# A change to a kernel

A Trainium2 kernel in raw Bass. Each change is traced through the code before it is run; then its result is given, and at the end why.

## The inputs

The reference program's inputs, by name, type and shape:

~~~text
L0_attn_x: float32 [2, 1024, 128]
L0_attn_Wq: float32 [128, 128]
L0_attn_bq: float32 [128]
L0_attn_Wk: float32 [128, 128]
L0_attn_bk: float32 [128]
L0_attn_Wv: float32 [128, 128]
L0_attn_bv: float32 [128]
L0_attn_Wm: float32 [128, 128]
L0_attn_bm: float32 [128]
L0_ffn_Wg: float32 [16, 128]
L0_ffn_We_gate: float32 [16, 64, 128]
L0_ffn_We_up: float32 [16, 64, 128]
L0_ffn_We_down: float32 [16, 128, 64]
L0_ffn_Ws_gate: float32 [256, 128]
L0_ffn_Ws_up: float32 [256, 128]
L0_ffn_Ws_down: float32 [128, 256]
L0_ffn_Wsg: float32 [1, 128]
~~~

## The kernel

This version passes the check below. Parts that the changes do not touch are left out, as marked.

~~~python
import concourse.bass as bass
from concourse import mybir
from contextlib import ExitStack
F32 = mybir.dt.float32
F32R = mybir.dt.float32r
BF16 = mybir.dt.bfloat16
U32 = mybir.dt.uint32
ALU = mybir.AluOpType
ACT = mybir.ActivationFunctionType
AX = mybir.AxisListType
P = 128
D = 128
B, S = 2, 1024
T = B * S
NT = T // P
CH = 512
TC = CH // P
NCH = T // CH
E, MH, SH = 16, 64, 256
EH = E * MH + SH
NF = EH // P
NR = E + 1
H, HS = 16, 8
SCALE = HS ** -0.5
NQ = 4
HQ = H // NQ
TB = S // P
CB = S // CH
ROWS = 9 * HS
SHIFT = ROWS
VC = HS + 1
EPS = 1e-5
BIG = -1e30
HALF0 = [(0, h, i, 0) for i in range(TC) for h in range(HQ)]
HALF1 = [(1, h, i, p) for i in range(TC) for h in range(HQ) for p in range(2)]
OLD = 5
TURNS = HALF0[:OLD] + ["max1"] + HALF0[OLD:] + HALF1[:2] + ["max0"] + HALF1[2:]
NTURN = len(TURNS)
UNITS = [(cc, j) for cc in range(CB) for j in range(TC * (cc + 1))]
NU = len(UNITS)
NN = B * NQ
def unit_shape(cc, j):
    q0 = max(CH * cc, P * j)
    return q0, CH * (cc + 1) - q0, P * j >= CH * cc
def turn_no(N, k):
    if N == NN:
        return NN * NTURN - 1
    return N * NTURN + k - (1 if N or k > OLD else 0)
def turns_at():
    def cost(turn):
        half, h, i, piece = (0, 0, 0, 0) if isinstance(turn, str) else turn
        return 150 + (CH if half > piece else (i + 1) * P)
    slots = [(u, h) for u in range(NU) for h in range(HQ)]
    share = [unit_shape(*UNITS[u])[1] + 100 for u, h in slots]
    total, all_turns = sum(share), sum(map(cost, TURNS))
    at, k, spent, time = {}, 0, 0, 0
    for slot, w in zip(slots, share):
        at[slot] = []
        time += w
        while k < NTURN and (spent + cost(TURNS[k]) / 2) * total <= time * all_turns:
            at[slot].append(k)
            spent += cost(TURNS[k])
            k += 1
    at[slots[-1]] += range(k, NTURN)
    return at
TURNS_AT = turns_at()
EARLY = TURNS.index("max0")
NPB = 3
NLAST = ((NN - 1) * NU + 1) * HQ
G_BANK, U_BANKS, C_BANK, EXTRA_BANK, Y_BANK, FRONT_BANK, SIDE_BANK = 0, (1, 2), 3, 4, 5, 6, 7
O_BANK, A_BANKS, ST_BANKS = 0, (1, 2, 3, 4), (5, 6, 7)
LAST_BANKS = (4, 6, 7, 5)
PROJ_BANKS = (1, 2, 3)
FRONT_BANK2 = 3
EARLY_KS = [k for k in range(EARLY) if k != OLD]
EARLY_TURNS = len(EARLY_KS)
def early_at():
    blocks = [(NCH - 2, 9)] + [(NCH - 1, f) for f in (0, 1, 2, 3, 4, 7, 8, 9)]
    return {(b, half): EARLY_KS[2 * i + half] for i, b in enumerate(blocks) for half in range(2)}
EARLY_AT = early_at()
TWO_FROM = 2 * 3
SECOND_Y = {(CB, 0): 0, (CB, 4): 1, (NCH - 1, 4): 2}
def st_bank(i):
    return ST_BANKS[i % len(ST_BANKS)] if i < NLAST else LAST_BANKS[(i - NLAST) % len(LAST_BANKS)]
def bank_of(a):
    if a < EARLY_TURNS:
        return FRONT_BANK if a > TWO_FROM and a % 2 else EXTRA_BANK
    return A_BANKS[a % len(A_BANKS)]
def turns_before(a):
    if a < EARLY_TURNS:
        return a - 1 if a > TWO_FROM else a
    return max(EARLY_TURNS, a - len(A_BANKS) + 1)
def macaron(nc, x_in, w_gate, w_up, w_down, w_route, Wq, bq, Wk, bk, Wv, bv, Wm, bm, out):
    ctx = ExitStack()
    with ctx:
        def sb(name, shape, dt=F32):
            return ctx.enter_context(nc.sbuf_tensor(name, shape, dt))
        def sem(name):
            return ctx.enter_context(nc.semaphore(name))
        x = sb("x", [P, NT, D])
        wgh = sb("wgh", [P, NF, P], F32R)
        wgl = sb("wgl", [P, NF, P], F32R)
        wuh = sb("wuh", [P, NF, P], F32R)
        wul = sb("wul", [P, NF, P], F32R)
# ... lines 105 to 109 left out
        wk = sb("wk", [P, P])
        wv = sb("wv", [P, P])
        wm = sb("wm", [P, P])
        bqk = sb("bqk", [P, 2])
        bqs = sb("bqs", [P, 1])
        bvc = sb("bvc", [P, 1])
        bmb = sb("bmb", [P, P])
        ident = sb("ident", [P, P])
        identb = sb("identb", [P, P], BF16)
        sel = sb("sel", [3 * NR, NF, P], BF16)
        iota_e = sb("iota_e", [P, E])
        neg_half = sb("neg_half", [P, TC])
        mask = sb("mask", [P, CH], BF16)
        st = sb("st", [P, 2, TC, 6])
        mv = sb("mv", [P, 2, TC, 2])
        ve = sb("ve", [P, 2, TC])
        rstd = sb("rstd", [P, 2, TC])
        xn = sb("xn", [P, 2, TC, D])
        xTh = sb("xTh", [P, 2, CH], F32R)
        xTl = sb("xTl", [P, 2, CH], F32R)
        xTa = sb("xTa", [P, CH])
        lgT = sb("lgT", [NR, CH])
        lg = sb("lg", [P, TC, NR])
        mx8 = sb("mx8", [P, TC, 8])
        ix8 = sb("ix8", [P, TC, 8], U32)
# ... lines 135 to 137 left out
        rw = sb("rw", [P, 3, TC])
        e1 = sb("e1", [P, TC, E])
        e2 = sb("e2", [P, TC, E])
        cf = sb("cf", [P, TC, NR])
        cr = sb("cr", [P, TC, NR])
        cp = sb("cp", [P, TC, 3, NR], BF16)
        cT = sb("cT", [3 * NR, 2, CH], BF16)
        Qs = sb("Qs", [P, NQ, CB, HQ, CH], BF16)
        Ks = sb("Ks", [P, NQ, CB, HQ, CH], BF16)
        pads = sb("pads", [P - ROWS, 2, CH], BF16)
        Vs = sb("Vs", [P, B, TB, H, VC])
        mmx = sb("mmx", [P, 2, 2, HQ, TC])
        m2 = sb("m2", [P, 2, HQ, TC, 2])
        srow = sb("srow", [HQ * TC, 2, 2, P], BF16)
        oT = sb("oT", [P, B, NQ, S])
        rec = sb("rec", [P, TC, H])
        at, atT = xn[:, 1, :, :], xTa
        pr = sb("pr", [P, NPB, HQ, CH])
        hh = sb("hh", [P, 2, CH], F32R)
        hl = sb("hl", [P, 2, CH], F32R)
        hid = pr[:].rearrange("p b h t -> p (b h) t")
        sg, su, hid_h, yT = hid[:, 0:2, :], hid[:, 2:5, :], hid[:, 5:7, :], hid[:, 7, :]
        spare0 = oT[:, 0, :, :].rearrange("p n t -> p (n t)")
        wg_in = spare0[:, 0:EH].rearrange("p (f q) -> p f q", q=P)
        wu_in = spare0[:, EH:2 * EH].rearrange("p (f q) -> p f q", q=P)
# ... lines 163 to 168 left out
        ps = ctx.enter_context(nc.psum_tensor("ps", [P, 8, CH], F32))
        parts = nc.dram_tensor("parts", [B, CB, NQ, 2, 3, HS, HQ, CH], BF16, kind="Internal").ap()
# ... lines 171 to 186 left out
        vstep = sem("vstep")
        out_stored = sem("out_stored")
        FFN_SEMS = ("ve_ready", "pow_done", "xn_ready", "xT_psum", "xTh_ready", "xTl_ready", "lgT_psum", "lgT_ready",
# ... lines 190 to 193 left out
        ffn_sems = [{n: sem(f"{n}{k}") for n in FFN_SEMS} for k in range(2)]
        bqs_ready = sem("bqs_ready")
        ve2_ready, pow2_done, xn2_ready = sem("ve2_ready"), sem("pow2_done"), sem("xn2_ready")
        xTa_psum, xTa_ready = sem("xTa_psum"), sem("xTa_ready")
        qk_psum, v_psum = sem("qk_psum"), sem("v_psum")
        qf_ready, part0_ready = sem("qf_ready"), sem("part0_ready")
        rest_ready = sem("rest_ready")
        part1_ready, part2_ready = sem("part1_ready"), sem("part2_ready")
        v_ready = sem("v_ready")
        parts_stored = sem("parts_stored")
        stack_loaded = [sem(f"stack_loaded{n}") for n in range(NQ)]
        shift_loaded = [sem(f"shift_loaded{h}") for h in range(2)]
        a_psum, a_done, max1_ready = sem("a_psum"), sem("a_done"), sem("max1_ready")
        st_psum, exp_done, p_masked, pv_done = sem("st_psum"), sem("exp_done"), sem("p_masked"), sem("pv_done")
        o_ready = sem("o_ready")
        ot_psum, at_done = sem("ot_psum"), sem("at_done")
        atT_psum, atT_ready = sem("atT_psum"), sem("atT_ready")
        mo_psum, xa_added = sem("mo_psum"), sem("xa_added")
        blk = ctx.enter_context(nc.Block())
        def ge(eng, s, v):
            if v > 0:
                eng.wait_ge(s, v)
        def xs(c):
            return x[:, c * TC:(c + 1) * TC, :]
        @blk.sync
        def _(sp):
# ... lines 220 to 232 left out
            sp.wait_ge(pads_done, 1)
            for stack, value in ((Qs, 0), (Ks, 1)):
                sp.dma_start(stack[ROWS:P, :, :, :, :].rearrange("r n c h t -> r (n c h) t"),
                             pads[:, value, :].unsqueeze(1).broadcast_to([P - ROWS, NQ * CB * HQ, CH])).then_inc(pads_loaded, 16)
            def store_parts(k):
                sp.wait_ge(part2_ready, k + 1)
                for n in range(NQ):
                    sp.dma_start(parts[k // CB, k % CB, n, :, :, :, :, :].rearrange("s a d h t -> (d h) (s a) t"),
                                 qp[k % 2][n * HQ * HS:(n + 1) * HQ * HS, :, :, :].rearrange("p s a t -> p (s a) t"))\
                        .then_inc(parts_stored, 16)
            def load_stack(b, n, chunks):
                for c in chunks:
                    def stacked(w, a0, a1):
                        return parts[b, c, n, w, a0:a1, :, :, :].rearrange("a d h t -> (a d) (h t)")
                    sp.dma_start(Ks[0:ROWS, n, c, :, :].rearrange("r h t -> r (h t)"),
                                 stacked(1, 0, 3).unsqueeze(0).broadcast_to([3, 3 * HS, HQ * CH])).then_inc(stack_loaded[n], 16)
                    for a in range(3):
                        sp.dma_start(Qs[a * 3 * HS:(a + 1) * 3 * HS, n, c, :, :].rearrange("r h t -> r (h t)"),
                                     stacked(0, a, a + 1).unsqueeze(0).broadcast_to([3, HS, HQ * CH])).then_inc(stack_loaded[n], 16)
                    if b and c == 0:
                        sp.dma_start(Qs[SHIFT:SHIFT + 2, n, :, :, :].rearrange("a c h t -> a (c h) t"),
                                     pads[0:2, 0, :].unsqueeze(1).broadcast_to([2, CB * HQ, CH])).then_inc(stack_loaded[n], 16)
            def load_shift(N, half):
                sp.wait_ge(a_done, (turn_no(N, TURNS.index("max0")) if half == 0 else turn_no(N + 1, OLD)) + 1)
                for part in range(2):
                    sp.dma_start(Qs[SHIFT + part:SHIFT + part + 1, N % NQ, half, :, :].rearrange("a h t -> a (h t)"),
                                 srow[:, half, part, :]).then_inc(shift_loaded[half], 16)
            store_parts(0)
            sp.wait_ge(parts_stored, NQ * 16)
# ... lines 262 to 286 left out
        def _(pool):
            done = [0]
            def step(ins):
                done[0] += 1
                ins.then_inc(const_step, 1)
                pool.wait_ge(const_step, done[0])
            def inv_sqrt(k, ready, done, n):
                pool.wait_ge(ready, n + 1)
                pool.tensor_tensor(rstd[:, k, :], ve[:, k, :], neg_half[:], ALU.pow).then_inc(done, 1)
            def front(s, c):
                inv_sqrt(0, s["ve_ready"], s["pow_done"], c)
            def side(c):
                inv_sqrt(1, ve2_ready, pow2_done, c)
# ... lines 300 to 304 left out
            front(s, 0)
            pool.iota(iota_e[:], pattern=[[1, E]], base=0, channel_multiplier=0, allow_small_or_imprecise_dtypes=True)\
                .then_inc(iota_done, 1)
            pool.memset(pads[:, 0, :], 0.0)
# ... lines 309 to 320 left out
            def low_h(s, g):
                if g < 0:
                    return
                pool.wait_ge(s["hh_ready"], g + 1)
                pool.tensor_tensor(hl[:, g % 2, :], hid_h[:, g % 2, :], hh[:, g % 2, :].bitcast(F32), ALU.subtract)\
                    .then_inc(s["hl_ready"], 1)
            def rest(k):
                pool.wait_ge(part0_ready, 2 * k + 2)
                pool.tensor_tensor(qr[k % 2], qf[k % 2], qp[k % 2][:, :, 0, :], ALU.subtract).then_inc(rest_ready, 1)
            def part2(k):
                pool.wait_ge(part1_ready, k + 1)
                pool.tensor_tensor(qp[k % 2][:, :, 2, :], qr[k % 2], qp[k % 2][:, :, 1, :], ALU.subtract).then_inc(part2_ready, 1)
            for c in range(NCH):
                for f in range(NF):
                    if c and f == 6:
                        side(c - 1)
                    low_h(s, c * NF + f - 2)
                    if f == 0 and c + 1 < NCH:
                        front(s, c + 1)
                    if c == 0 and f == 3:
                        pool.memset(Vs[:], 1.0).then_inc(vpads_done, 1)
                    if c == 0 and f == 6:
                        step(pool.memset(mask[:], 0.0))
                        last = mask[:, CH - P:CH]
                        pool.affine_select(out=last, in_=last, compare_op=ALU.is_ge, fill=BIG, base=0,
                                           pattern=[[-1, P]], channel_multiplier=1).then_inc(mask_done, 1)
            low_h(s, NCH * NF - 2)
            low_h(s, NCH * NF - 1)
            side(NCH - 1)
            rest(NCH - 2)
            part2(NCH - 2)
            rest(NCH - 1)
            part2(NCH - 1)
            for U in range(NN * NU):
                cc, j = UNITS[U % NU]
                if unit_shape(cc, j)[2]:
                    pool.wait_ge(exp_done, (U + 1) * HQ)
                    v = pr[:, U % NPB, :, 0:P]
                    pool.affine_select(out=v, in_=v, compare_op=ALU.is_ge, fill=0.0, base=0,
                                       pattern=[[0, HQ], [1, P]], channel_multiplier=-1).then_inc(p_masked, 1)
                if U == (NN - 1) * NU + 4:
                    front(ffn_sems[1], 0)
            s = ffn_sems[1]
            for c in range(NCH):
                for f in range(NF):
                    if f == 0 and c + 1 < NCH:
                        front(s, c + 1)
                    low_h(s, c * NF + f - 2)
# ... lines 369 to 371 left out
        def _(act):
            class Ffn:
                def __init__(self, s):
                    self.s = s
                def silu(self, c, f):
                    s, g = self.s, c * NF + f
                    act.wait_ge(s["g_psum"], g + 1)
                    ge(act, s["su_done"], g - 1)
                    act.activation(sg[:, f % 2, :], ps[:, G_BANK, :], ACT.Silu).then_inc(s["sg_ready"], 1)
                def evac_xT(self, c, bank=FRONT_BANK):
                    act.wait_ge(self.s["xT_psum"], c + 1)
                    act.activation(xTh[:, c % 2, :], ps[:, bank, :], ACT.Copy).then_inc(self.s["xTh_ready"], 1)
                def evac_lgT(self, c, bank=FRONT_BANK):
                    act.wait_ge(self.s["lgT_psum"], c + 1)
                    act.activation(lgT[:], ps[0:NR, bank, :], ACT.Copy).then_inc(self.s["lgT_ready"], 1)
                def tanh(self, c):
                    act.wait_ge(self.s["dz_ready"], c + 1)
                    act.activation(th[:], dz[:], ACT.Tanh, scale=0.5).then_inc(self.s["th_ready"], 1)
                def evac_cT(self, c, bank=FRONT_BANK):
                    act.wait_ge(self.s["cT_psum"], c + 1)
                    act.activation(cT[:, c % 2, :], ps[0:3 * NR, bank, 0:CH // 2].bitcast(BF16), ACT.Copy)\
                        .then_inc(self.s["cT_ready"], 1)
                def high_h(self, g):
                    if g < 0:
                        return
                    act.wait_ge(self.s["h_ready"], g + 1)
                    ge(act, self.s["h_used"], g - 1)
                    act.activation(hh[:, g % 2, :], hid_h[:, g % 2, :], ACT.Copy).then_inc(self.s["hh_ready"], 1)
                def evac_y(self, c):
                    act.wait_ge(self.s["h_used"], (c + 1) * NF)
                    ge(act, self.s["yb_psum"], c)
                    act.activation(yT, ps[:, Y_BANK, :], ACT.Copy).then_inc(self.s["yT_ready"], 1)
                def run(self, before, after, weights_out=False):
                    for c in range(NCH):
                        for f in range(NF):
                            if c and f == 3:
                                self.evac_y(c - 1)
                            if c + 1 < NCH:
                                if f == 3:
                                    self.evac_xT(c + 1)
                                if f == 5:
                                    self.evac_lgT(c + 1)
                            before(c, f)
                            if c or f:
                                self.silu(c, f)
                            if f == 1 and (c or not weights_out):
                                self.evac_cT(c)
                            self.high_h(c * NF + f - 2)
                            after(c, f)
                            if f == 7 and c + 1 < NCH:
                                self.tanh(c + 1)
                    self.high_h(NCH * NF - 2)
                    self.high_h(NCH * NF - 1)
                    self.evac_y(NCH - 1)
            def evac_xTa(k, bank=SIDE_BANK):
                act.wait_ge(xTa_psum, k + 1)
                ge(act, v_psum, k)
                act.activation(xTa[:], ps[:, bank, :], ACT.Copy).then_inc(xTa_ready, 1)
            def evac_qk(k, s):
                act.wait_ge(qk_psum, 2 * k + s + 1)
                ge(act, part2_ready, k - 1)
                bias, scale = (bqs[:, 0:1], SCALE) if s == 0 else (bqk[:, 1:2], 1.0)
                act.activation(qf[k % 2][:, s, :], ps[:, SIDE_BANK, :], ACT.Identity, bias=bias, scale=scale).then_inc(qf_ready, 1)
            def evac_v(k):
                act.wait_ge(v_psum, k + 1)
                j = (k % CB) * TC
                if k == 0:
                    act.wait_ge(vpads_done, 1)
                act.activation(Vs[:, k // CB, j:j + TC, :, 0:HS],
                               ps[:, SIDE_BANK, :].rearrange("p (t h d) -> p t h d", h=H, d=HS), ACT.Copy).then_inc(v_ready, 1)
            def part0(k, s):
                act.wait_ge(qf_ready, 2 * k + s + 1)
                ge(act, parts_stored, (k - 1) * NQ * 16)
                act.activation(qp[k % 2][:, s, 0, :], qf[k % 2][:, s, :], ACT.Copy).then_inc(part0_ready, 1)
            def part1(k):
                act.wait_ge(rest_ready, k + 1)
                act.activation(qp[k % 2][:, :, 1, :], qr[k % 2], ACT.Copy).then_inc(part1_ready, 1)
# ... lines 449 to 466 left out
            def evac_o(K):
                N, cc = K // 2, K % 2
                act.wait_ge(pv_done, N * NU + (TC if cc == 0 else NU))
                if K == 0:
                    act.wait_ge(parts_stored, NCH * NQ * 16)
                act.activation(oT[:, N // NQ, N % NQ, cc * CH:(cc + 1) * CH], ps[:, O_BANK, :], ACT.Copy)\
                    .then_inc(o_ready, 1)
            def evac_atT(k, bank):
                act.wait_ge(atT_psum, k + 1)
                ge(act, mo_psum, k)
                act.activation(atT[:], ps[:, bank, :], ACT.Identity, bias=bvc[:, 0:1]).then_inc(atT_ready, 1)
            def side1(c, f):
                if f == 7 and c < CB:
                    evac_atT(CB + c, SIDE_BANK)
            def high(w, src, loaded):
                act.wait_ge(loaded, 16)
                act.activation(w, src, ACT.Copy).then_inc(high_parts, 1)
# ... lines 484 to 538 left out
        def _(pe):
            class Ffn:
                def __init__(self, s):
                    self.s = s
                def product(self, dst, high, low, c):
                    pe.matmul(dst, high, xTh[:, c % 2, :], start=True, stop=False)
                    pe.matmul(dst, high, xTl[:, c % 2, :], start=False, stop=False)
                    return pe.matmul(dst, low, xTh[:, c % 2, :], start=False, stop=True)
                def turn_x(self, c, bank=FRONT_BANK):
                    pe.wait_ge(self.s["xn_ready"], c + 1)
                    for t in range(TC):
                        ins = pe.transpose(ps[:, bank, t * P:(t + 1) * P], xn[:, 0, t, :], ident[:])
                    ins.then_inc(self.s["xT_psum"], 1)
                def logits(self, c, bank=FRONT_BANK):
                    pe.wait_ge(self.s["xTl_ready"], c + 1)
                    self.product(ps[0:NR, bank, :], wrh[:], wrl[:], c).then_inc(self.s["lgT_psum"], 1)
                def turn_logits(self, c, bank=FRONT_BANK):
                    pe.wait_ge(self.s["lgT_ready"], c + 1)
                    for t in range(TC):
                        ins = pe.transpose(ps[:, bank, t * NR:(t + 1) * NR], lgT[:, t * P:(t + 1) * P], ident[0:NR, 0:NR])
                    ins.then_inc(self.s["lg_psum"], 1)
                def turn_weights(self, c, bank=FRONT_BANK):
                    pe.wait_ge(self.s["cp_ready"], c + 1)
                    for t in range(TC):
                        ins = pe.transpose(ps[0:3 * NR, bank, 0:CH // 2].bitcast(BF16)[:, t * P:(t + 1) * P],
                                           cp[:, t, :, :].rearrange("p a r -> p (a r)"), identb[:])
                    ins.then_inc(self.s["cT_psum"], 1)
                def up(self, c, f, between=lambda: None):
                    s, g = self.s, c * NF + f
                    ge(pe, s["sg_ready"], g)
                    self.product(ps[:, G_BANK, :], wgh[:, f, :], wgl[:, f, :], c).then_inc(s["g_psum"], 1)
                    between()
                    ge(pe, s["su_done"], g - 1)
                    self.product(ps[:, U_BANKS[f % 2], :], wuh[:, f, :], wul[:, f, :], c).then_inc(s["u_psum"], 1)
# ... lines 573 to 595 left out
                def turn_y(self, c, bank=SIDE_BANK):
                    pe.wait_ge(self.s["yT_ready"], c + 1)
                    for t in range(TC):
                        ins = pe.transpose(ps[:, bank, t * P:(t + 1) * P], yT[:, t * P:(t + 1) * P], ident[:])
                    ins.then_inc(self.s["yb_psum"], 1)
                def run(self, early, after, weights_turned=False):
                    for c in range(NCH):
                        for f in range(NF):
                            early(c, f, 0)
                            if f == 1 and (c or not weights_turned):
                                self.up(c, f, lambda: self.turn_weights(c))
                            elif c or f:
                                self.up(c, f)
                            early(c, f, 1)
                            self.weights(c * NF + f - 1)
                            self.down(c * NF + f - 3)
                            if c + 1 < NCH:
                                if f == 2:
                                    self.turn_x(c + 1)
                                if f == 4:
                                    self.logits(c + 1)
                                if f == 5:
                                    self.turn_logits(c + 1)
                            after(c, f)
                    self.weights(NCH * NF - 1)
                    for g in range(NCH * NF - 3, NCH * NF):
                        self.down(g)
                        after(NCH, g - NCH * NF)
            first, second = Ffn(ffn_sems[0]), Ffn(ffn_sems[1])
            def turn_xa(k, bank=SIDE_BANK):
                pe.wait_ge(xn2_ready, k + 1)
                for t in range(TC):
                    ins = pe.transpose(ps[:, bank, t * P:(t + 1) * P], xn[:, 1, t, :], ident[:])
                ins.then_inc(xTa_psum, 1)
            def project_qk(k, s):
                if s == 0:
                    pe.wait_ge(xTa_ready, k + 1)
                else:
                    pe.wait_ge(qf_ready, 2 * k + 1)
                pe.matmul(ps[:, SIDE_BANK, :], (wq, wk)[s][:], xTa[:], start=True, stop=True).then_inc(qk_psum, 1)
            def project_v(k):
                pe.wait_ge(qf_ready, 2 * k + 2)
                for t in range(TC):
                    ins = pe.matmul(ps[:, SIDE_BANK, t * P:(t + 1) * P], xTa[:, t * P:(t + 1) * P], wv[:],
                                    start=True, stop=True)
                ins.then_inc(v_psum, 1)
            def side0(c, f):
                if c == NCH:
                    if f == -3:
                        pe.wait_ge(first.s["h_ready"], NCH * NF)
                        a_turn(0, EARLY)
                        a_turn(0, EARLY + 1)
                    else:
                        a_turn(0, EARLY + 4 + f)
                    return
                if c >= 2:
                    if f == 0:
                        project_qk(c - 2, 1)
                    if f == 1:
                        project_v(c - 2)
                if c >= 1:
                    if f == 4:
                        ge(pe, v_ready, c - 1)
                        first.turn_y(c - 1)
                    if f == 8:
                        turn_xa(c - 1)
                    if f == 9:
                        project_qk(c - 1, 0)
            def a_turn(N, k):
                n, a = N % NQ, turn_no(N, k)
                if k == 0:
                    pe.wait_ge(stack_loaded[n], (4 if N == 0 else 8 if N < NQ else 17) * 16)
                    if N == 0:
                        pe.wait_ge(pads_loaded, 2 * 16)
                if N == 0 and TURNS[k] == HALF1[0]:
                    pe.wait_ge(stack_loaded[0], 8 * 16)
                bank, turn = bank_of(a), TURNS[k]
                ge(pe, a_done, turns_before(a))
                if turn == "max0" or turn == "max1":
                    if turn == "max0":
                        half, M = 0, N
                        pe.wait_ge(a_done, turn_no(N, TURNS.index(HALF0[-1])) + 1)
                    else:
                        half, M = 1, N - 1
                        pe.wait_ge(max1_ready, M + 1)
                    pe.transpose(ps[0:HQ * TC, bank, 0:P],
                                 mmx[:, M % 2, half, :, :].rearrange("p h i -> p (h i)"), ident[:]).then_inc(a_psum, 1)
                    return
                half, h, i, piece = turn
                w = CH if half > piece else (i + 1) * P
                pe.matmul(ps[:, bank, 0:w], Qs[:, n, half, h, i * P:(i + 1) * P], Ks[:, n, piece, h, 0:w],
                          start=True, stop=True).then_inc(a_psum, 1)
            def early(c, f, half):
                if ((c, f), half) in EARLY_AT:
                    a_turn(0, EARLY_AT[(c, f), half])
            def scores_t(U, h):
                N, (cc, j) = U // NU, UNITS[U % NU]
                n, i = N % NQ, U * HQ + h
                ge(pe, exp_done, i + 1 - len(ST_BANKS if i < NLAST else LAST_BANKS))
                if h == 0 and j == 0:
                    pe.wait_ge(shift_loaded[cc], (N + 1) * 2 * 16)
                w = unit_shape(cc, j)[1]
                if i == NLAST:
                    pe.wait_ge(a_done, turn_no(NN, OLD) + 1)
                pe.matmul(ps[:, st_bank(i), 0:w],
                          Ks[:, n, j // TC, h, (j % TC) * P:(j % TC + 1) * P],
                          Qs[:, n, cc, h, CH - w:CH], start=True, stop=True).then_inc(st_psum, 1)
            def pv(U):
                N, (cc, j) = U // NU, UNITS[U % NU]
                q0, w, diag = unit_shape(cc, j)
                pe.wait_ge(exp_done, (U + 1) * HQ)
                if diag:
                    pe.wait_ge(p_masked, N * TB + j + 1)
                if j == 0:
                    ge(pe, o_ready, 2 * N + cc)
                for h in range(HQ):
                    ins = pe.matmul(ps[32 * h:32 * h + VC, O_BANK, CH - w:CH], Vs[:, N // NQ, j, (N % NQ) * HQ + h, :],
                                    pr[:, U % NPB, h, 0:w], start=j == 0, stop=j == TC * (cc + 1) - 1,
                                    tile_position=(0, 32 * h))
                ins.then_inc(pv_done, 1)
            def turn_o(k, i, bank):
                for n in range(NQ):
                    t0 = (k % CB) * CH + i * P
                    ins = pe.transpose(ps[:, bank, n * P:(n + 1) * P], oT[:, k // CB, n, t0:t0 + P], ident[:])
                ins.then_inc(ot_psum, 1)
            def turn_at(k, bank):
                pe.wait_ge(at_done, (k + 1) * TC)
                for t in range(TC):
                    ins = pe.transpose(ps[:, bank, t * P:(t + 1) * P], at[:, t, :], ident[:])
                ins.then_inc(atT_psum, 1)
            def project_out(k, bank):
                pe.wait_ge(atT_ready, k + 1)
                for t in range(TC):
                    ins = pe.matmul(ps[:, bank, t * P:(t + 1) * P], atT[:, t * P:(t + 1) * P], wm[:], start=True, stop=True)
                ins.then_inc(mo_psum, 1)
            def side1(c, f):
                if c == NCH:
                    return
                k = CB + c
                if c < CB:
                    if f == 0:
                        pe.wait_ge(o_ready, 2 * NN)
                        ge(pe, xa_added, k if c else 0)
                        turn_o(k, 0, SIDE_BANK)
                        turn_o(k, 1, EXTRA_BANK)
                    if f in (2, 4):
                        pe.wait_ge(at_done, k * TC + f - 1)
# ... lines 743 to 747 left out
                if (c, f) in SECOND_Y:
                    if c == CB:
                        pe.wait_ge(xa_added, NCH)
                    ge(pe, second.s["y_added"], SECOND_Y[c, f])
                    second.turn_y(SECOND_Y[c, f])
            pe.wait_ge(ident_done, 1)
            first.turn_x(0)
            pe.wait_ge(wrl_ready, 1)
            first.logits(0)
            first.turn_logits(0)
            pe.wait_ge(low_parts, 2)
            first.up(0, 0)
            pe.wait_ge(sel_done, 1)
            pe.wait_ge(attn_w_loaded, 8 * 16)
            first.run(early, side0)
            first.turn_y(NCH - 1, FRONT_BANK)
            for k in range(EARLY + 4, NTURN):
                a_turn(0, k)
                if k == EARLY + 4:
                    project_qk(NCH - 2, 1)
                if k == EARLY + 6:
                    project_v(NCH - 2)
                if k == EARLY + 11:
                    turn_xa(NCH - 1, FRONT_BANK)
                if k == EARLY + 14:
                    pe.wait_ge(v_ready, NCH - 1)
                    project_qk(NCH - 1, 0)
                if k == EARLY + 17:
                    project_qk(NCH - 1, 1)
                if k == EARLY + 20:
                    project_v(NCH - 1)
            pe.wait_ge(v_ready, NCH)
            for U in range(NN * NU):
                N, u = U // NU, U % NU
                for h in range(HQ):
                    scores_t(U, h)
                    for k in TURNS_AT[u, h]:
                        if N + 1 < NN or k == OLD:
                            a_turn(N + 1, k)
                if U:
                    pv(U - 1)
                if N == NN - 1:
                    k = 0 if u < TC else 1
                    if u in (0, TC):
                        if k == 1:
                            pe.wait_ge(xa_added, 1)
                        for i in range(3):
                            turn_o(k, i, PROJ_BANKS[i])
                    if u in (1, TC + 1):
                        pe.wait_ge(at_done, k * TC + 1)
                        turn_o(k, 3, PROJ_BANKS[0])
                    if u in (2, TC + 2):
                        turn_at(k, PROJ_BANKS[1])
                    if u in (3, TC + 3):
                        project_out(k, PROJ_BANKS[0])
                    if u == 5:
                        pe.wait_ge(at_done, TC + 3)
# ... lines 805 to 807 left out
                    if u == 8:
                        second.turn_logits(0, FRONT_BANK2)
            pv(NN * NU - 1)
            second.turn_weights(0, FRONT_BANK2)
            pe.wait_ge(xa_added, 2)
            pe.wait_ge(o_ready, 2 * NN)
            second.up(0, 0)
            second.run(lambda c, f, half: None, side1, weights_turned=True)
            pe.wait_ge(second.s["y_added"], NCH - 1)
            second.turn_y(NCH - 1)
        @blk.vector
        def _(dve):
            steps = [0]
            def step(ins):
                steps[0] += 1
                ins.then_inc(vstep, 1)
                dve.wait_ge(vstep, steps[0])
            def statistics(k, c, ready):
# ... lines 826 to 830 left out
                step(ins)
                dve.tensor_scalar(ve[:, k, :], mv[:, k, :, 1], EPS, None, ALU.add).then_inc(ready, 1)
            def normalise_x(k, c, done, xn_ready):
                dve.wait_ge(done, c + 1)
                for t in range(TC):
                    ins = dve.tensor_scalar(xn[:, k, t, :], x[:, c * TC + t, :], mv[:, k, t, 0:1], rstd[:, k, t:t + 1],
                                            ALU.subtract, ALU.mult)
                ins.then_inc(xn_ready, 1)
            class Ffn:
                def __init__(self, s):
                    self.s = s
                def stats(self, c):
                    statistics(0, c, self.s["ve_ready"])
                def norm(self, c):
                    ge(dve, self.s["xT_psum"], c)
                    normalise_x(0, c, self.s["pow_done"], self.s["xn_ready"])
                def low_xT(self, c, bank=FRONT_BANK):
                    dve.wait_ge(self.s["xTh_ready"], c + 1)
                    dve.tensor_tensor(xTl[:, c % 2, :], ps[:, bank, :], xTh[:, c % 2, :].bitcast(F32), ALU.subtract)\
                        .then_inc(self.s["xTl_ready"], 1)
                def route(self, c, bank=FRONT_BANK):
                    s = self.s
                    dve.wait_ge(s["lg_psum"], c + 1)
# ... lines 854 to 882 left out
                def times_u(self, g):
                    s, f = self.s, g % NF
                    dve.wait_ge(s["sg_ready"], g + 1)
                    dve.wait_ge(s["u_psum"], g + 1)
                    ge(dve, s["h_ready"], g - 2)
                    dve.tensor_tensor(su[:, g % 3, :], ps[:, U_BANKS[f % 2], :], sg[:, f % 2, :], ALU.mult).then_inc(s["su_done"], 1)
# ... lines 889 to 896 left out
                def add_y(self, c, bank=SIDE_BANK):
                    dve.wait_ge(self.s["yb_psum"], c + 1)
                    dve.tensor_tensor(xs(c), ps[:, bank, :].rearrange("p (t d) -> p t d", d=D), xs(c), ALU.add)\
                        .then_inc(self.s["y_added"], 1)
                def run(self, early, after, stats_ahead=False):
                    for c in range(NCH):
                        for f in range(NF):
                            early(c, f, 0)
                            self.times_u(c * NF + f)
                            early(c, f, 1)
                            self.times_c(c * NF + f - 1)
                            if c + 1 < NCH:
                                if f == 3:
                                    self.low_xT(c + 1)
                                if f == 6:
                                    self.route(c + 1)
                                if f == 7:
                                    self.experts(c + 1)
                                if f == 8:
                                    self.weigh(c + 1)
                            after(c, f)
                            if f == 0 and c + 1 < NCH and not stats_ahead:
                                self.stats(c + 1)
                            if f == (0 if stats_ahead else 1) and c + 1 < NCH:
                                self.norm(c + 1)
                            if f == 9 and c + 2 < NCH and stats_ahead:
                                self.stats(c + 2)
                    self.times_c(NCH * NF - 1)
            first, second = Ffn(ffn_sems[0]), Ffn(ffn_sems[1])
            def stats_a(k):
                dve.wait_ge(first.s["y_added"], k + 1)
                statistics(1, k, ve2_ready)
            def norm_a(k):
                ge(dve, xTa_psum, k)
                normalise_x(1, k, pow2_done, xn2_ready)
            def rest(k):
                dve.wait_ge(part0_ready, 2 * k + 2)
                dve.tensor_tensor(qr[k % 2], qf[k % 2], qp[k % 2][:, :, 0, :], ALU.subtract).then_inc(rest_ready, 1)
            def part2(k):
                dve.wait_ge(part1_ready, k + 1)
                dve.tensor_tensor(qp[k % 2][:, :, 2, :], qr[k % 2], qp[k % 2][:, :, 1, :], ALU.subtract).then_inc(part2_ready, 1)
            def side0(c, f):
                if c >= 1:
                    if f == 5:
                        first.add_y(c - 1)
                        stats_a(c - 1)
                    if f == 7:
                        norm_a(c - 1)
                if c >= 2:
                    if f == 2:
                        rest(c - 2)
                    if f == 4:
                        part2(c - 2)
            def early(c, f, half):
                if ((c, f), half) in EARLY_AT:
                    a_turn(0, EARLY_AT[(c, f), half])
            def a_turn(N, k):
                a = turn_no(N, k)
                dve.wait_ge(a_psum, a + 1)
                bank, turn = bank_of(a), TURNS[k]
                if turn == "max0" or turn == "max1":
                    half = int(turn[3])
                    ge(dve, shift_loaded[half], (N - half) * 2 * 16)
                    step(dve.tensor_scalar(srow[:, half, 0, :], ps[0:HQ * TC, bank, 0:P], -1.0, None, ALU.mult))
                    dve.scalar_tensor_tensor(out=srow[:, half, 1, :], in0=ps[0:HQ * TC, bank, 0:P], scalar=-1.0,
                                             in1=srow[:, half, 0, :], op0=ALU.mult, op1=ALU.subtract).then_inc(a_done, 1)
                    return
                half, h, i, piece = turn
                dst = m2[:, N % 2, h, i, piece:piece + 1] if half else mmx[:, N % 2, 0, h, i:i + 1]
                if half > piece:
                    dve.reduce_max(dst, ps[:, bank, :], AX.X).then_inc(a_done, 1)
                else:
                    w = (i + 1) * P
                    dve.tensor_tensor_reduce(out=ps[:, bank, 0:w], in0=ps[:, bank, 0:w], in1=mask[:, CH - w:CH], scale=1.0,
                                             scalar=-3e38, op0=ALU.add, op1=ALU.max, accum_out=dst).then_inc(a_done, 1)
                if k == NTURN - 1:
                    dve.wait_ge(a_done, a + 1)
                    dve.tensor_tensor(mmx[:, N % 2, 1, :, :], m2[:, N % 2, :, :, 0], m2[:, N % 2, :, :, 1],
                                      ALU.max).then_inc(max1_ready, 1)
            def normalise(k, i, bank):
                dve.wait_ge(ot_psum, k * TC + i + 1)
                heads = ps[:, bank, :].rearrange("p (h v) -> p h v", v=32)
                step(dve.reciprocal(rec[:, i, :], heads[:, :, HS]))
                if i == 0:
                    ge(dve, atT_psum, k)
                dve.tensor_tensor(at[:, i, :].rearrange("p (h d) -> p h d", d=HS), heads[:, :, 0:HS],
                                  rec[:, i, :].unsqueeze(2).broadcast_to([P, H, HS]), ALU.mult).then_inc(at_done, 1)
            def add_out(k, bank):
                dve.wait_ge(mo_psum, k + 1)
                dve.tensor_tensor(xs(k), ps[:, bank, :].rearrange("p (t d) -> p t d", d=D), xs(k), ALU.add).then_inc(xa_added, 1)
            def side1(c, f):
                if c < CB:
                    if f == 1:
                        normalise(CB + c, 0, SIDE_BANK)
                        normalise(CB + c, 1, EXTRA_BANK)
                    if f in (3, 5):
                        normalise(CB + c, (f + 1) // 2, SIDE_BANK)
# ... lines 994 to 998 left out
            def low(n, w, src, high):
                dve.wait_ge(high_parts, n)
                dve.tensor_tensor(w, src, high.bitcast(F32), ALU.subtract).then_inc(low_parts, 1)
# ... lines 1002 to 1006 left out
            first.low_xT(0)
            low(2, wgl[:], wg_in, wgh[:])
            low(3, wul[:], wu_in, wuh[:])
            dve.wait_ge(iota_done, 1)
            first.route(0)
            first.experts(0)
            first.weigh(0)
            dve.wait_ge(x_rest_loaded, 16)
            dve.wait_ge(attn_w_loaded, 8 * 16)
            first.run(early, side0)
            for k in range(EARLY, NTURN):
                a_turn(0, k)
                if k == EARLY + 4:
                    first.add_y(NCH - 1, FRONT_BANK)
                    stats_a(NCH - 1)
                if k == EARLY + 8:
                    norm_a(NCH - 1)
            for N in range(1, NN):
                for k in range(NTURN):
                    a_turn(N, k)
            a_turn(NN, OLD)
            for c in range(NCH):
                ins = dve.tensor_tensor(xs(c), xs(c), bmb[:].unsqueeze(1).broadcast_to([P, TC, D]), ALU.add)
            step(ins)
            for i in range(TC):
                normalise(0, i, PROJ_BANKS[i % 3])
            add_out(0, PROJ_BANKS[0])
            dve.wait_ge(xa_added, 1)
# ... lines 1035 to 1045 left out
            second.stats(1)
            second.run(lambda c, f, half: None, side1, stats_ahead=True)
            second.add_y(NCH - 1)
_OUT = ("out_dram", (B, S, D))
def kernel(**inputs):
# ... lines 1051 to 1069 left out
    args = [nc.dram_tensor(n, v.shape, mybir.dt.from_np(v.dtype), kind="ExternalInput").ap() for n, v in arrays.items()]
    args.append(nc.dram_tensor(_OUT[0], (T, D), F32, kind="ExternalOutput").ap())
# ... lines 1072 to 1075 left out
~~~

## The check

Each version is built for the chip and then run in the instruction-level simulator with its race detector on. The run must end, and the outputs must be finite and agree with the reference within bounds. A version can fail by a data race, a semaphore race, a deadlock, NaN or inf, wrong values, a read of memory that it has not written, or a refusal by the build. The simulator fills memory that was never written with NaN and refuses most reads of bytes that still belong to an earlier tile.

## Change 1, to the kernel above

~~~diff
--- before.py
+++ after.py
@@ -31,10 +31,10 @@
 VC = HS + 1
 EPS = 1e-5
 BIG = -1e30
-HALF0 = [(0, h, i, 0) for i in range(TC) for h in range(HQ)]
-HALF1 = [(1, h, i, p) for i in range(TC) for h in range(HQ) for p in range(2)]
+HALF0 = [(0, h, i) for i in range(TC) for h in range(HQ)]
+HALF1 = [(1, h, i) for i in range(TC) for h in range(HQ)]
 OLD = 5
-TURNS = HALF0[:OLD] + ["max1"] + HALF0[OLD:] + HALF1[:2] + ["max0"] + HALF1[2:]
+TURNS = HALF0[:OLD] + ["max1"] + HALF0[OLD:] + HALF1[:1] + ["max0"] + HALF1[1:]
 NTURN = len(TURNS)
 UNITS = [(cc, j) for cc in range(CB) for j in range(TC * (cc + 1))]
 NU = len(UNITS)
@@ -48,8 +48,8 @@
     return N * NTURN + k - (1 if N or k > OLD else 0)
 def turns_at():
     def cost(turn):
-        half, h, i, piece = (0, 0, 0, 0) if isinstance(turn, str) else turn
-        return 150 + (CH if half > piece else (i + 1) * P)
+        half, h, i = (0, 0, 0) if isinstance(turn, str) else turn
+        return 150 + half * CH + (i + 1) * P
     slots = [(u, h) for u in range(NU) for h in range(HQ)]
     share = [unit_shape(*UNITS[u])[1] + 100 for u, h in slots]
     total, all_turns = sum(share), sum(map(cost, TURNS))
@@ -64,7 +64,7 @@
     at[slots[-1]] += range(k, NTURN)
     return at
 TURNS_AT = turns_at()
-EARLY = TURNS.index("max0")
+EARLY = TURNS.index(HALF1[0])
 NPB = 3
 NLAST = ((NN - 1) * NU + 1) * HQ
 G_BANK, U_BANKS, C_BANK, EXTRA_BANK, Y_BANK, FRONT_BANK, SIDE_BANK = 0, (1, 2), 3, 4, 5, 6, 7
@@ -75,21 +75,29 @@
 EARLY_KS = [k for k in range(EARLY) if k != OLD]
 EARLY_TURNS = len(EARLY_KS)
 def early_at():
-    blocks = [(NCH - 2, 9)] + [(NCH - 1, f) for f in (0, 1, 2, 3, 4, 7, 8, 9)]
+    blocks = [(NCH - 2, 9)] + [(NCH - 1, f) for f in (0, 1, 2, 3, 4, 7, 8)]
     return {(b, half): EARLY_KS[2 * i + half] for i, b in enumerate(blocks) for half in range(2)}
 EARLY_AT = early_at()
 TWO_FROM = 2 * 3
 SECOND_Y = {(CB, 0): 0, (CB, 4): 1, (NCH - 1, 4): 2}
 def st_bank(i):
     return ST_BANKS[i % len(ST_BANKS)] if i < NLAST else LAST_BANKS[(i - NLAST) % len(LAST_BANKS)]
-def bank_of(a):
-    if a < EARLY_TURNS:
-        return FRONT_BANK if a > TWO_FROM and a % 2 else EXTRA_BANK
-    return A_BANKS[a % len(A_BANKS)]
-def turns_before(a):
-    if a < EARLY_TURNS:
-        return a - 1 if a > TWO_FROM else a
-    return max(EARLY_TURNS, a - len(A_BANKS) + 1)
+def place_turns():
+    bank = [FRONT_BANK if a > TWO_FROM and a % 2 else EXTRA_BANK for a in range(EARLY_TURNS)]
+    before = [a - 1 if a > TWO_FROM else a for a in range(EARLY_TURNS)]
+    turns = [TURNS[k] for N in range(NN) for k in range(NTURN) if N or k != OLD] + [TURNS[OLD]]
+    at, read = 0, [EARLY_TURNS] * len(A_BANKS)
+    for a in range(EARLY_TURNS, len(turns)):
+        two = turns[a] in HALF1
+        at += two and at % 2
+        taken = [(at + b) % len(A_BANKS) for b in range(2 if two else 1)]
+        bank.append(A_BANKS[taken[0]])
+        before.append(max(read[b] for b in taken))
+        for b in taken:
+            read[b] = a + 1
+        at += len(taken)
+    return bank, before
+BANK_OF, TURNS_BEFORE = place_turns()
 def macaron(nc, x_in, w_gate, w_up, w_down, w_route, Wq, bq, Wk, bk, Wv, bv, Wm, bm, out):
     ctx = ExitStack()
     with ctx:
@@ -119,7 +127,7 @@
         sel = sb("sel", [3 * NR, NF, P], BF16)
         iota_e = sb("iota_e", [P, E])
         neg_half = sb("neg_half", [P, TC])
-        mask = sb("mask", [P, CH], BF16)
+        mask = sb("mask", [P, 2 * CH], BF16)
         st = sb("st", [P, 2, TC, 6])
         mv = sb("mv", [P, 2, TC, 2])
         ve = sb("ve", [P, 2, TC])
@@ -147,7 +155,6 @@
         pads = sb("pads", [P - ROWS, 2, CH], BF16)
         Vs = sb("Vs", [P, B, TB, H, VC])
         mmx = sb("mmx", [P, 2, 2, HQ, TC])
-        m2 = sb("m2", [P, 2, HQ, TC, 2])
         srow = sb("srow", [HQ * TC, 2, 2, P], BF16)
         oT = sb("oT", [P, B, NQ, S])
         rec = sb("rec", [P, TC, H])
@@ -203,7 +210,7 @@
         parts_stored = sem("parts_stored")
         stack_loaded = [sem(f"stack_loaded{n}") for n in range(NQ)]
         shift_loaded = [sem(f"shift_loaded{h}") for h in range(2)]
-        a_psum, a_done, max1_ready = sem("a_psum"), sem("a_done"), sem("max1_ready")
+        a_psum, a_done = sem("a_psum"), sem("a_done")
         st_psum, exp_done, p_masked, pv_done = sem("st_psum"), sem("exp_done"), sem("p_masked"), sem("pv_done")
         o_ready = sem("o_ready")
         ot_psum, at_done = sem("ot_psum"), sem("at_done")
@@ -341,7 +348,7 @@
                         pool.memset(Vs[:], 1.0).then_inc(vpads_done, 1)
                     if c == 0 and f == 6:
                         step(pool.memset(mask[:], 0.0))
-                        last = mask[:, CH - P:CH]
+                        last = mask[:, 2 * CH - P:2 * CH]
                         pool.affine_select(out=last, in_=last, compare_op=ALU.is_ge, fill=BIG, base=0,
                                            pattern=[[-1, P]], channel_multiplier=1).then_inc(mask_done, 1)
             low_h(s, NCH * NF - 2)
@@ -645,8 +652,8 @@
                         pe.wait_ge(first.s["h_ready"], NCH * NF)
                         a_turn(0, EARLY)
                         a_turn(0, EARLY + 1)
-                    else:
-                        a_turn(0, EARLY + 4 + f)
+                    if f == -2:
+                        a_turn(0, EARLY + 2)
                     return
                 if c >= 2:
                     if f == 0:
@@ -669,22 +676,24 @@
                         pe.wait_ge(pads_loaded, 2 * 16)
                 if N == 0 and TURNS[k] == HALF1[0]:
                     pe.wait_ge(stack_loaded[0], 8 * 16)
-                bank, turn = bank_of(a), TURNS[k]
-                ge(pe, a_done, turns_before(a))
+                bank, turn = BANK_OF[a], TURNS[k]
+                ge(pe, a_done, TURNS_BEFORE[a])
                 if turn == "max0" or turn == "max1":
                     if turn == "max0":
                         half, M = 0, N
                         pe.wait_ge(a_done, turn_no(N, TURNS.index(HALF0[-1])) + 1)
                     else:
                         half, M = 1, N - 1
-                        pe.wait_ge(max1_ready, M + 1)
+                        pe.wait_ge(a_done, turn_no(M, NTURN - 1) + 1)
                     pe.transpose(ps[0:HQ * TC, bank, 0:P],
                                  mmx[:, M % 2, half, :, :].rearrange("p h i -> p (h i)"), ident[:]).then_inc(a_psum, 1)
                     return
-                half, h, i, piece = turn
-                w = CH if half > piece else (i + 1) * P
-                pe.matmul(ps[:, bank, 0:w], Qs[:, n, half, h, i * P:(i + 1) * P], Ks[:, n, piece, h, 0:w],
-                          start=True, stop=True).then_inc(a_psum, 1)
+                half, h, i = turn
+                for piece in range(half + 1):
+                    w = CH if half > piece else (i + 1) * P
+                    ins = pe.matmul(ps[:, bank + piece, 0:w], Qs[:, n, half, h, i * P:(i + 1) * P], Ks[:, n, piece, h, 0:w],
+                                    start=True, stop=True)
+                ins.then_inc(a_psum, 1)
             def early(c, f, half):
                 if ((c, f), half) in EARLY_AT:
                     a_turn(0, EARLY_AT[(c, f), half])
@@ -761,20 +770,20 @@
             pe.wait_ge(attn_w_loaded, 8 * 16)
             first.run(early, side0)
             first.turn_y(NCH - 1, FRONT_BANK)
-            for k in range(EARLY + 4, NTURN):
+            for k in range(EARLY + 3, NTURN):
                 a_turn(0, k)
+                if k == EARLY + 3:
+                    project_qk(NCH - 2, 1)
                 if k == EARLY + 4:
-                    project_qk(NCH - 2, 1)
+                    project_v(NCH - 2)
                 if k == EARLY + 6:
-                    project_v(NCH - 2)
-                if k == EARLY + 11:
                     turn_xa(NCH - 1, FRONT_BANK)
-                if k == EARLY + 14:
+                if k == EARLY + 8:
                     pe.wait_ge(v_ready, NCH - 1)
                     project_qk(NCH - 1, 0)
-                if k == EARLY + 17:
+                if k == EARLY + 9:
                     project_qk(NCH - 1, 1)
-                if k == EARLY + 20:
+                if k == EARLY + 11:
                     project_v(NCH - 1)
             pe.wait_ge(v_ready, NCH)
             for U in range(NN * NU):
@@ -789,7 +798,9 @@
                 if N == NN - 1:
                     k = 0 if u < TC else 1
                     if u in (0, TC):
-                        if k == 1:
+                        if k == 0:
+                            pe.wait_ge(a_done, turn_no(NN, OLD) + 1)
+                        else:
                             pe.wait_ge(xa_added, 1)
                         for i in range(3):
                             turn_o(k, i, PROJ_BANKS[i])
@@ -953,7 +964,7 @@
             def a_turn(N, k):
                 a = turn_no(N, k)
                 dve.wait_ge(a_psum, a + 1)
-                bank, turn = bank_of(a), TURNS[k]
+                bank, turn = BANK_OF[a], TURNS[k]
                 if turn == "max0" or turn == "max1":
                     half = int(turn[3])
                     ge(dve, shift_loaded[half], (N - half) * 2 * 16)
@@ -961,18 +972,11 @@
                     dve.scalar_tensor_tensor(out=srow[:, half, 1, :], in0=ps[0:HQ * TC, bank, 0:P], scalar=-1.0,
                                              in1=srow[:, half, 0, :], op0=ALU.mult, op1=ALU.subtract).then_inc(a_done, 1)
                     return
-                half, h, i, piece = turn
-                dst = m2[:, N % 2, h, i, piece:piece + 1] if half else mmx[:, N % 2, 0, h, i:i + 1]
-                if half > piece:
-                    dve.reduce_max(dst, ps[:, bank, :], AX.X).then_inc(a_done, 1)
-                else:
-                    w = (i + 1) * P
-                    dve.tensor_tensor_reduce(out=ps[:, bank, 0:w], in0=ps[:, bank, 0:w], in1=mask[:, CH - w:CH], scale=1.0,
-                                             scalar=-3e38, op0=ALU.add, op1=ALU.max, accum_out=dst).then_inc(a_done, 1)
-                if k == NTURN - 1:
-                    dve.wait_ge(a_done, a + 1)
-                    dve.tensor_tensor(mmx[:, N % 2, 1, :, :], m2[:, N % 2, :, :, 0], m2[:, N % 2, :, :, 1],
-                                      ALU.max).then_inc(max1_ready, 1)
+                half, h, i = turn
+                w = half * CH + (i + 1) * P
+                scores = ps[:, bank:bank + half + 1, :].rearrange("p b t -> p (b t)")[:, 0:w]
+                dve.tensor_tensor_reduce(out=scores, in0=scores, in1=mask[:, 2 * CH - w:2 * CH], scale=1.0, scalar=-3e38,
+                                         op0=ALU.add, op1=ALU.max, accum_out=mmx[:, N % 2, half, h, i:i + 1]).then_inc(a_done, 1)
             def normalise(k, i, bank):
                 dve.wait_ge(ot_psum, k * TC + i + 1)
                 heads = ps[:, bank, :].rearrange("p (h v) -> p h v", v=32)
@@ -1016,10 +1020,10 @@
             first.run(early, side0)
             for k in range(EARLY, NTURN):
                 a_turn(0, k)
-                if k == EARLY + 4:
+                if k == EARLY + 2:
                     first.add_y(NCH - 1, FRONT_BANK)
                     stats_a(NCH - 1)
-                if k == EARLY + 8:
+                if k == EARLY + 4:
                     norm_a(NCH - 1)
             for N in range(1, NN):
                 for k in range(NTURN):
~~~

### Trace

1. The diff in order.
- HALF0 and HALF1 become triples; HALF1 drops from 32 to 16 turns; TURNS, `cost` and EARLY follow.
- `early_at` loses block (3, 9). `place_turns` replaces `bank_of` and `turns_before` and gives HALF1 turns two PSUM banks.
- `mask` grows to [P, 1024] bf16; `m2` and `max1_ready` go.
- Pool: the causal part moves to the last 128 columns of `mask`.
- PE: `side0` tail, `a_turn` (two matmuls, one increment), projection positions, a new `a_done` wait before `turn_o(0, ...)`.
- DVE: one `tensor_tensor_reduce` over one or two banks into `mmx`; `add_y` and `norm_a` move.

2. Indices. TC = HQ = 4 gives 16 + 16 turns plus two maxes, so NTURN = 34. k = 0-4 HALF0, 5 max1, 6-16 HALF0, 17 HALF1[0], 18 max0, 19-33 HALF1. EARLY = 17. EARLY_KS is 17 less one = 16 entries. `early_at` has 1 + 7 = 8 blocks, hence 16 keys, indices 0 to 15: no overrun and none left out. The retained blocks keep their places, so early turns a = 0..15 use banks 4 and 6 at the same points and with the same waits as before.

3. Does `place_turns` number turns as `turn_no` does? Its list skips k = 5 for N = 0 and appends one max1: 34·NN entries. `turn_no(0,4)` = 4, `turn_no(0,6)` = 5, `turn_no(1,0)` = 33, `turn_no(NN, OLD)` = 34·NN - 1, the last entry. The numbering agrees.

4. Banks by hand, `at` = 0, `read` = [16]*4.
- a = 16 (k = 17): taken 0, 1, so banks 1 and 2, before 16; read[0] = read[1] = 17.
- a = 17 (max0): taken 2, bank 3, before 16; read[2] = 18, `at` = 3.
- a = 18 (k = 19): `at` is raised to 4, banks 1 and 2, before 17.
- a = 19 (k = 20): taken 2, 3, banks 3 and 4, before max(18, 16) = 18.
Pairs always start at an even `at`, so they are (1,2) or (3,4), adjacent for `bank + piece`. `before` takes the latest reader of both banks. Every recorded value is at most a, so no turn waits for itself. Adding `False` to `at` for a single turn is harmless.

5. Could the late first-FFN work still own those banks? `pe.wait_ge(first.s["h_ready"], NCH * NF)` precedes a = 16. That is h 39, behind the reads of U banks 1 and 2 by `times_u` and the weight use. `times_c` is partly left out, but bank 3 was already taken under this wait before (old a = 18 gave A_BANKS[2] = 3). Bank 4 is first retaken at a = 19 with `a_done` at 18, past all 16 early turns. Down accumulates in bank 5, outside A_BANKS.

6. Tail of `side0`: f = -3 issues k = 17, 18; f = -2 issues 19; f = -1 nothing; the later loop starts at EARLY + 3 = 20. Each k occurs once. The HALF1[0] wait for `stack_loaded[0]` at 8·16 still meets k = 17, now later than before.

7. The two matmuls: only the second increments `a_psum`. Is the first ordered? The Trainium skill's TensorE page states that matmuls start and complete in program order, so the last increment covers both. Each is at most 512 fp32, one bank, `start=True`.

8. DVE read: w = 512 + (i+1)·128. For i = 0, w = 640: bank 0..511 from piece 0 and 128 columns from piece 1, exactly what was written. For i = 3, w = 1024. For half = 0, w = 128..512 in one bank. `mask[:, 1024 - w:1024]` ends in the causal 128 columns and is zero before; `memset(mask[:])` covers all 1024. Is a DVE operand over two banks legal? `ps` is [P, 8, 512] fp32, the merged dims are contiguous, and the skill's advanced-details page says one instruction may read several PSUM banks; its PSUM page records VectorE accesses, writes included, stepping into the next bank. The output is fp32 and only one input is in PSUM. Both banks are free of PE until `a_done` passes.

9. max1 without `max1_ready`: `mmx[:, N % 2, 1, h, i]` is written by the accumulator of the instruction that increments `a_done`. PE waits `turn_no(M, NTURN-1) + 1`, all 16 HALF1 turns of M. For M = 0 that is 33. Each cell is written once per N; reuse of the parity comes two N later, after PE has passed the transpose and its `a_psum`. The removed combining op had no other printed consumer. Half 0 keeps its own wait: `turn_no(0,16) + 1` = 16.

10. Does max1 still come early enough? Shares total 23232, costs 7520 + 556 + 15712 = 23788, factor 1.024. Slot (0,0), limit 626: k = 0, 1. Slot (0,1), limit 1253: k = 2, 3. Slot (0,2), limit 1880: k = 4 at 1315, k = 5 at 1657. So OLD is issued at u = 0, h = 2. That precedes `scores_t` at NLAST (u = 1), the u = 4 wait for `shift_loaded[1]`, and the new wait before `turn_o(0, ...)`. No cycle: DVE needs only `a_psum` and older shift loads there. Remaining turns are flushed into the last slot.

11. Is the new wait needed and sufficient? PROJ_BANKS 1-3 could hold the final max1; waiting for the last `a_done` clears every A bank, and later bank 4 has the same wait at NLAST.

12. Projection chain for N = 0. DVE: `add_y(3)` after k = 19, `norm_a(3)` after k = 21. PE issues `turn_y(3, 6)` before k = 20, whose bank 6 was last read at a = 15; a = 16 waited for 16. PE: qk(2,1) at 20, v(2) at 21, `turn_xa(3)` at 23, qk(3,0) at 25, 26 and v(3) at 28, all below 34. `norm_a` needs `xTa_psum` 3 and pool's `side(3)`; neither needs a PE turn after 21. `evac_xTa(3)` needs `v_psum` 3, given at k = 21. `xn2_ready` 4 follows `y_added` 4, so bank 6 is free for `turn_xa`. Bank 7 is not an A bank.

13. SP: `load_shift` uses `turn_no` with `TURNS.index("max0")` = 18 and OLD; at those counts all reads of the half's Qs are done, since DVE has consumed those matmuls. SP's outer order is left out, but relative turn order is kept.

14. Space: `mask` adds 1024 B per partition and `m2` frees 256 B, net 768 B. The full total cannot be formed, with allocations left out.

15. Weighing. No fault followed from the printed lines. The riskiest new access is the two-bank in-place reduce, closed by `before.append(max(read[b] for b in taken))` on the PE side and `dve.wait_ge(a_psum, a + 1)` on the DVE side. Residual risk lies in the builder's handling of a two-bank operand and in SBUF space. The forecast is a pass.

Verdict before the run: it passes the check (chance of passing: 86 in 100).

### Result

The version passed the check.

## Why change 1 passed

A near version failed with a data race:

~~~text
PsumBankConflict: PSUM bank conflict (core 0): PE WRITE(ps) and the earlier DVE READ(ps) both use PSUM bank 3, partitions 0-31, and nothing orders them: the earlier instruction is DVE instruction #838 and engine PE is only synchronized with DVE instructions through #837.
Prior Instruction I-6987 : DVE TensorScalarPtr wait:S[shift_loaded1]>=224 out=[dt.bfloat16@srow_set+256:[[512, 16], [1, 128]]] in=[dt.float32@ps_set+1536:[[4096, 16], [1, 128]], -1] op0=AluOpType.mult reverse0=False op1=AluOpType.bypass reverse1=False apply_transpose=False is_tensor_scalar_addr=False is_scalar_tensor_tensor=False is_tensor_tensor_scan=False negate_second_output=False  update:S[vstep]++1
[cut]
~~~

From that version to this one:

~~~diff
--- before.py
+++ after.py
@@ -799,5 +799,7 @@
                     k = 0 if u < TC else 1
                     if u in (0, TC):
-                        if k == 1:
+                        if k == 0:
+                            pe.wait_ge(a_done, turn_no(NN, OLD) + 1)
+                        else:
                             pe.wait_ge(xa_added, 1)
                         for i in range(3):
~~~

The easiest place to break is the hand-over of PSUM from the score turns to the output projection. `place_turns` starts the first stack's late turns at `at` = 0 and ends that stack at 34. Each later stack adds 52, a multiple of 4, so the appended final max1 meets `at` = 398, index 2, bank 3. `PROJ_BANKS = (1, 2, 3)` gives the same bank to `turn_o(0, 2, ...)`. PE issues max1 in slot (0, 2) of the last stack and `turn_o` later in that unit. PE program order does not wait for DVE's read.

The near version lacks `pe.wait_ge(a_done, turn_no(NN, OLD) + 1)` at that place. Its message names a DVE read with `shift_loaded1` >= 224, which is (8 - 1) * 2 * 16, so N = NN and max1, at `ps_set+1536`, bank 3. PE is synchronized only through DVE #837, and the read is #838. The PE writer is not printed; it is likely the third `turn_o`.

The kernel before the change had no such wait at `turn_o`: 8 * 50 - 1 = 399, and 399 % 4 = 3 put max1 in bank 4, outside `PROJ_BANKS`, with the wait at `i == NLAST` before bank 4's reuse. The rule is the message's. The Trainium skill's PSUM page also asks for a semaphore by bank and quadrant.

On a chip. No chip run of this version is shown, and a pass in the simulator leaves that open.

The trace in hindsight. Step 11 decided it: it says the final max1 may lie in banks 1 to 3 and closes that with the added wait. It did not compute the bank, which is index 398 % 4 = 2, bank 3. Step 15 then ranks the two-bank reduce as riskiest, while the near run broke at the `turn_o` hand-over. No step's conclusion is false, but step 8 credits the skill's PSUM page with the measured VectorE accesses that step into the next bank, and they stand on its SBUF page. The pass settles, for build and simulator, step 15's doubts about the two-bank operand and SBUF space. Step 5 leaned on the partly left-out `times_c`, and step 13 on SP's left-out outer order.

To carry over. When a change alters how many turns rotate over PSUM banks, recompute the bank of the last turn before another user takes those banks. If they now coincide, check that the new writer waits for that turn's reader.
